# A change to a kernel

A Trainium2 kernel in raw Bass for eight cores. Each change is traced through the code before it is run; then its result is given, and at the end why.

## The inputs

From the reference program:

~~~python
kernel_name = 'mk_adaln_d1_jaxref_r8_4d2b70'
~~~

The reference program's inputs, by name, type and shape, before any split over the cores:

~~~text
L0_attn_x: float32 [8, 512, 128]
L0_attn_Wqkv: float32 [384, 128]
L0_attn_Wg: float32 [16, 128]
L0_attn_bg: float32 [16]
L0_attn_Wb: float32 [16, 128]
L0_attn_bb: float32 [16]
L0_attn_Wout: float32 [128, 128]
L0_ffn_norm1_w: float32 [128]
L0_ffn_norm2_w: float32 [128]
L0_ffn_wq: float32 [128, 128]
L0_ffn_wk: float32 [128, 128]
L0_ffn_wv: float32 [128, 128]
L0_ffn_wo: float32 [128, 128]
L0_ffn_router_w: float32 [128, 8]
L0_ffn_sh_gate: float32 [128, 256]
L0_ffn_sh_up: float32 [128, 256]
L0_ffn_sh_down: float32 [256, 128]
L0_ffn_e_gate: float32 [8, 128, 256]
L0_ffn_e_up: float32 [8, 128, 256]
L0_ffn_e_down: float32 [8, 256, 128]
L0_c: float32 [8, 128]
L0_wmod: float32 [128, 768]
~~~

## The kernel

This version passes the check below. Parts that the changes do not touch are left out, as marked.

~~~python
from contextlib import ExitStack
import concourse.bass as bass
from concourse import mybir
F32 = mybir.dt.float32
BF16 = mybir.dt.bfloat16
F32R = mybir.dt.float32r
ALU = mybir.AluOpType
ACT = mybir.ActivationFunctionType
AX = mybir.AxisListType.X
AXY = mybir.AxisListType.XY
P = 128
def adaln_block(nc, x, c, wmod, w_in, w_out, biases, w_attn, w_rout, norms, w_experts, out):
    T, D = x.shape
    H = (w_in.shape[1] - 3 * D) // 2
    DH = D // H
    NT = T // P
    E = w_rout.shape[1]
    FF = w_experts.shape[2] // 3
    NF = FF // P
    NE = E + 1
    LN_EPS, RMS_EPS, L2_EPS = 1e-5, 1e-6, 1e-12
    SCALE = float(DH) ** -0.5
    assert D == P and NT * P == T
    NSEG = P // H
    L = T // NSEG
    C = DH
    N = L // C
    R = 2 * DH
    HALF = N // 2
    WARM_START = 10
    WARM_H = 4
    WARM_SCORES = 1
    WARM_NORM = 4
    DIAGONALS_AT = 5
    KK_NEAR = 2
    WARM_KK = 2
    FACTORS_AFTER = (0, 0, 1, 1, 2, 1, 1, 2)
    assert sum(FACTORS_AFTER) == C
    NO = 4
    QPART = (0, 0, 0, 1, 1, 2)
    KPART = (0, 1, 2, 0, 1, 0)
    ROWS = DH * len(QPART)
    MROWS = 3
    NP = H // 2
    HT, TPH = T // 2, NT // 2
    NU = 2 * TPH
    PLACED = 3
    GP = 3
    GC = DH + 1
    NM = NE * NF
    LAG = 8
    NGU = 4
    FIRST_WEIGHED = (4, 7)
    WPARTS = 2
    rows_dram = nc.dram_tensor("score_rows", [2, NP - PLACED, 2, DH, len(QPART), T], BF16, kind="Internal").ap()
    comb_dram = nc.dram_tensor("combine_rows", [2, TPH * E, P], F32, kind="Internal").ap()
    top = ExitStack()
    with top:
        def sem(name):
            return top.enter_context(nc.semaphore(name))
        def sb(name, shape, dt=F32, stack=top):
            return stack.enter_context(nc.sbuf_tensor(name, shape, dt))
        psum = top.enter_context(nc.psum_tensor("psum", [P, 8, 512], F32))
        def bank(i):
            return psum[:, i, :]
        x_tok = sb("x_tok", [P, NT, D])
        rows = sb("rows", [P, 4, D])
        ident = sb("ident", [P, P])
# ... lines 69 to 76 left out
        w_in_sb = sb("w_in_sb", [P, 3 * D + 2 * H])
        w_out_sb = sb("w_out_sb", [P, D])
        w_attn_sb = sb("w_attn_sb", [P, 4, D])
        w_rout_sb = sb("w_rout_sb", [P, E])
        norm_w = sb("norm_w", [P, 2])
        place = sb("place", [P, 2, 3, PLACED, P], BF16)
        ones_rows = sb("ones_rows", [P, 1])
        v_ext = sb("v_ext", [P, NT, H, 32])
        rank = sb("rank", [P, TPH, E])
        mpad = sb("mpad", [P, 2, TPH, P], BF16)
        gather = sb("gather", [P, GP, 2, GC])
        oT = sb("oT", [P, T])
        gb_col = sb("gb_col", [P, 1])
        s_x = sem("x_loaded")
        s_w = sem("attention1_weights_loaded")
        s_c = sem("condition_loaded")
        s_wf = sem("ffn_weights_loaded")
        s_we = [sem(f"expert_weights_loaded{i}") for i in range(2)]
        s_const = sem("pool_constants")
        s_ident = sem("identity")
        s_silu = sem("condition_silu")
        s_wide = sem("condition_wide")
        s_mod = sem("modulation_products")
        s_rows = sem("modulation_rows")
        s_gates = sem("modulation_guarded")
        s_cols = sem("modulation_columns")
        s_stats = sem("ln_statistics")
        s_var = sem("ln_variances")
        s_rstd = sem("roots")
        s_xn = sem("x_normalised")
        s_xnT = sem("x_transposed")
        s_hT = sem("h_modulated")
        s_proj = sem("projected")
        s_qkv_act = sem("projection_out_act")
# ... lines 111 to 161 left out
        s_vch = sem("vector_chain")
# ... lines 163 to 165 left out
        with ExitStack() as gdn:
            def gb(name, shape, dt=F32):
                return sb(name, shape, dt, gdn)
# ... lines 169 to 177 left out
            PPS = sum(N * (C - j) * R for j in range(C))
# ... lines 179 to 205 left out
            TB = C * HALF * R * DH
# ... lines 207 to 211 left out
            SS, SD = (NSEG - 1) * DH * DH, (NSEG - 1) * D
# ... lines 213 to 219 left out
            PAIRS, NEAR = pairs_at[C - 1], pairs_at[KK_NEAR]
            kkp = tb1[:, TB - DH * PAIRS:TB].rearrange("p (d c) -> p d c", d=DH)
            kn_psum = bank(0).rearrange("p (d n i) -> p d n i", d=DH, i=C)
            def column(flat, j):
                return flat[:, pairs_at[j]:pairs_at[j + 1]].rearrange("p (n i) -> p n i", n=N)
# ... lines 225 to 236 left out
        def fb(name, shape, dt=F32):
            return sb(name, shape, dt, ffn)
# ... lines 239 to 254 left out
        NX = 4
# ... lines 256 to 258 left out
        after = ex[:, :, :, :].rearrange("p b k t -> p (b k t)")
        SL = max(NGU * HT, 2 * 2 * HT)
        sl = after[:, 0:NGU * HT].rearrange("p (b t) -> p b t", t=HT)
        cb = (cb_first, after[:, SL:SL + E * HT].rearrange("p (e t n) -> p e t n", e=E, n=P))
        NH = 32
# ... lines 264 to 329 left out
        s_wlo = sem("expert_weights_low")
        s_h2hi = sem("h2_high")
        s_h2lo = sem("h2_low")
        s_prod = sem("silu_times_up")
        s_wtd = [sem(f"expert_hidden_weighted{h}") for h in range(2)]
        s_wd = sem("down_weights_loaded")
        s_y0 = sem("residuals_added")
        s_dn = sem("expert_down")
        s_dT = sem("dT_out")
        s_fin = sem("block_out")
        s_st = sem("stored")
        s_normw = sem("norm_weights_scaled")
        NWA, NWF = 3, 3
        turns = [(h, p) for h in range(2) for p in range(NP)]
        NW = len(turns)
        groups = []
        for w, (h, p) in enumerate(turns):
            if p % GP == 0:
                groups.append([])
            groups[-1].append(w)
        group_of = [next(g for g, ws in enumerate(groups) if w in ws) for w in range(NW)]
        contexts_of = [1 + max(group_of[w] for w in range(NW) if turns[w][0] == h) for h in range(2)]
        TAIL = (("context_rows", 1, 4), ("output_projection", 3, 5), ("residual", 4, 5), ("rms", 5, 6),
                ("rms_root", 7, 6), ("rms_scale", 9, 7), ("h2_rows", 10, 10), ("h2_rest", 12, 12),
                ("logits", 12, 11), ("best_logit", 13, 11), ("find_first", 14, 11), ("second_logit", 15, 12),
# ... lines 355 to 357 left out
        LAST_SLOT = max(at for _, at, _ in TAIL)
        FIRST_TAIL = (NP + 2) * NU + 4
        def tail_at(h, slot):
            return [(kind, h, 0) for kind, *at in TAIL if at[h] == slot]
# ... lines 362 to 426 left out
        def released(u):
            reader, kind = readers[u[0]]
            until = order.index((kind, u[1], u[2])) + 1
            kinds = [k for r, k in readers.values() if r is reader]
            return reader, sum(s[0] in kinds for s in order[:until])
        def ring_bank(u):
            return bank(place_of[u] % 3)
        def tiles(h):
            return range(h * TPH, (h + 1) * TPH)
        def half_of(h):
            return slice(h * HT, (h + 1) * HT)
        def head(g):
            return slice(64 * g, 64 * (g + 1))
        block = top.enter_context(nc.Block())
        @block.sync
        def _(sp):
            sp.dma_start(x_tok[:, :, :], x.rearrange("(t p) d -> p t d", p=P)).then_inc(s_x, 16)
            sp.dma_start(w_in_sb[:, :], w_in).then_inc(s_w, 16)
            sp.dma_start(bias_sb[:, :], biases).then_inc(s_w, 16)
            sp.dma_start(w_out_sb[:, :], w_out).then_inc(s_w, 16)
            sp.dma_start(w_attn_sb[:, :, :], w_attn).then_inc(s_wf, 16)
            sp.dma_start(w_rout_sb[:, :], w_rout).then_inc(s_wf, 16)
            sp.dma_start(norm_w[:, :], norms).then_inc(s_wf, 16)
            sp.wait_ge(s_oT, 1)
            for e in range(2):
                sp.dma_start(w_raw[:, e, :], w_experts[:, e, 0:2 * FF]).then_inc(s_we[e], 16)
            def store(i, first, n, part, broadcast, ready, value):
                sp.wait_ge(ready, value)
                src = parts[PLACED * 2 * DH:P, i, part:part + 1, :] if broadcast else parts[PLACED * 2 * DH:P, i, part:part + n, :]
                if broadcast and n > 1:
                    src = src.broadcast_to([P - PLACED * 2 * DH, n, T])
                dst = rows_dram[i].rearrange("p g d r t -> (p g d) r t")
                sp.dma_start(dst[:, first:first + n, :], src).then_inc(s_stored[i], 16)
            store(0, 0, 3, 0, True, s_p1, 1)
            store(1, 5, 1, 0, True, s_p1, 2)
            store(0, 3, 2, 1, True, s_p2, 1)
            store(1, 3, 2, 0, False, s_p2, 2)
            store(0, 5, 1, 2, True, s_p3[0], 1)
            store(1, 0, 3, 0, False, s_p3[1], 1)
            sp.wait_ge(s_rows_set, 1)
            for i in range(2):
                sp.wait_ge(s_stored[i], 16 * 3)
                for g in range(2):
                    dst = (ks if i else qs)[64 * g:64 * g + ROWS, PLACED:NP, :]
                    sp.dma_start(dst, rows_dram[i, :, g].rearrange("p d r t -> (d r) p t")).then_inc(s_spread[i], 16)
            for e in range(2, NE):
                sp.wait_ge(s_wlo, WPARTS * (e - 1))
                sp.dma_start(w_raw[:, e % 2, :], w_experts[:, e, 0:2 * FF]).then_inc(s_we[e % 2], 16)
                if e == 2:
                    sp.dma_start(w_down[:, :, :], w_experts[:, :, 2 * FF:3 * FF]).then_inc(s_wd, 16)
            for h in range(2):
                sp.wait_ge(s_cmT, h + 1)
                sp.dma_start(comb_dram[h], combT[:, :]).then_inc(s_cst, 16)
                sp.wait_ge(s_cst, 16 * (h + 1))
                if h:
                    sp.wait_ge(s_pv, 2 * NW)
                spread = comb_dram[h].rearrange("(t e) n -> e t n", e=E)
                per = E // 4
                for e in range(E):
                    sp.dma_start(cb[h][:, e], spread[e].partition_broadcast(P)).then_inc(s_cld[h][e // per], 16)
            for tt in range(NT):
                sp.wait_ge(s_fin, tt + 1)
                sp.dma_start(out[tt * P:(tt + 1) * P, :], x_tok[:, tt, :]).then_inc(s_st, 16)
            sp.wait_ge(s_st, 16 * NT)
            sp.wait_ge(s_cst, 32)
        @block.gpsimd
        def _(pool):
            done = [0]
            def link(ins):
                done[0] += 1
                ins.then_inc(s_pch, 1)
                pool.wait_ge(s_pch, done[0])
            link(pool.memset(ident[:, :], 0.0))
            link(pool.affine_select(out=ident[:, :], in_=ident[:, :], compare_op=ALU.not_equal, fill=1.0, base=0,
                                    pattern=[[-1, P]], channel_multiplier=1))
            pool.sem_inc(s_ident, 1)
            pool.memset(eps_wide[:, 0, :], LN_EPS).then_inc(s_const, 1)
            pool.memset(eps_wide[:, 1, :], D * RMS_EPS).then_inc(s_const, 1)
# ... lines 505 to 508 left out
            def root(s_from, value, src, small, dst, s_to):
                n = dst.shape[1]
                pool.wait_ge(s_from, value)
                link(pool.tensor_tensor(above[:, 0:n], src, eps_wide[:, small, 0:n], ALU.add))
                pool.tensor_tensor(dst, above[:, 0:n], minus_half[:, 0:n], ALU.pow).then_inc(s_to, 1)
            root(s_var, NT, mv[:, :, 1], 0, rstd[:, :], s_rstd)
            link(pool.memset(head_mask[:, :], 1.0))
            link(pool.affine_select(out=head_mask[:, :], in_=head_mask[:, :], compare_op=ALU.is_ge, fill=0.0, base=0,
                                    pattern=[[-DH, H]], channel_multiplier=1))
            link(pool.affine_select(out=head_mask[:, :], in_=head_mask[:, :], compare_op=ALU.is_ge, fill=0.0, base=DH - 1,
                                    pattern=[[DH, H]], channel_multiplier=-1))
            link(pool.memset(gdiag[:, :, :, :], 0.0))
            link(pool.memset(sprod[:, 1:N, DH:R, :, DH:DH + 1], 0.0))
            link(pool.tensor_copy(rep[:, :, :, :], ident[:, :].rearrange("p (s h) -> p s h", s=NSEG).unsqueeze(3).broadcast_to([P, NSEG, H, DH])))
            pool.sem_inc(s_mask, 1)
            pool.wait_ge(s_gates, 1)
            pool.wait_ge(s_w, 16 * NWA)
            link(pool.tensor_tensor(w_out_sb[:, :], w_out_sb[:, :], rows[:, 0, :], ALU.mult))
            n3 = "p d (n i) -> p n i d"
            q4, k4 = (t[:, :, :].rearrange("p d (n i) -> p d n i", i=C) for t in (qn, kn))
            pool.wait_ge(s_decay, 1)
            pool.tensor_tensor(bdm[:, :, :, :], dm[:, :, :, :], gl[:, 1, :].rearrange("p (n i) -> p n i", i=C).unsqueeze(3).broadcast_to([P, N, C, C]), ALU.mult).then_inc(s_rhs, 1)
            diagonal = gdiag[:, :, :, :].rearrange("p n k r -> p n (k r)")[:, :, DH:DH * R:R + 1]
            pool.tensor_copy(diagonal, gm[:, :, C - 1:C].broadcast_to([P, N, DH])).then_inc(s_gdiag, 1)
            pool.wait_ge(s_kn, 1)
            pool.tensor_tensor(wz[:, :, :, DH:R], kn[:, :, :].rearrange(n3, i=C),
                               bgm[:, :, :].unsqueeze(3).broadcast_to([P, N, C, DH]), ALU.mult).then_inc(s_rhs, 1)
            pool.tensor_tensor(kd[:, :, :, :], kn[:, :, :].rearrange(n3, i=C),
                               dm[:, :, C - 1, :].unsqueeze(3).broadcast_to([P, N, C, DH]), ALU.mult).then_inc(s_kd, 1)
# ... lines 538 to 575 left out
            def split_maxima(w):
                pool.wait_ge(*released(("scores", w, NU - 1)))
                if w >= 2:
                    pool.wait_ge(s_ring, place_of[("maxima", w - 2, 0)] + 1)
                hi, mid, lo = (mpad[:, w % 2].rearrange("p t (g c) -> p t g c", g=2)[:, :, :, ROWS + i] for i in range(MROWS))
                m, a, b = negm[:, w % 2], mrest[:, w % 2, 0], mrest[:, w % 2, 1]
                link(pool.tensor_copy(hi, m))
                link(pool.tensor_tensor(a, m, hi, ALU.subtract))
                link(pool.tensor_copy(mid, a))
                pool.tensor_tensor(lo, a, mid, ALU.subtract).then_inc(s_mpart, 1)
            def maxima_beside(w):
                h, p = turns[w]
                pool.wait_ge(*released(("maxima", w, 0)))
                if p >= PLACED:
                    pool.wait_ge(s_spread[0], 32)
                pool.tensor_tensor(qs[:, p, half_of(h)], mrows[:, w % 2, :], qs[:, p, half_of(h)], ALU.add).then_inc(s_beside, 1)
            def weights_low(e, i):
                pool.wait_ge(s_whi, e + 1)
                piece = slice(i * 2 * FF // WPARTS, (i + 1) * 2 * FF // WPARTS)
                pool.tensor_tensor(w_lo[:, e, piece], w_raw[:, e % 2, piece], w_hi[:, e, piece], ALU.subtract).then_inc(s_wlo, 1)
            def weigh(u):
                h, e = u // NM, u % NM // NF - 1
                if u % NF == 0 and e % (E // 4) == 0:
                    pool.wait_ge(s_cld[h][e // (E // 4)], 16 * (E // 4))
                pool.wait_ge(s_prod, u + 1)
                pool.tensor_tensor(hid[:, u % NH, :], hid[:, u % NH, :], cb[h][:, e].rearrange("p t n -> p (t n)"), ALU.mult).then_inc(s_wtd[h], 1)
            for kind, a, b in order:
# ... lines 603 to 609 left out
                    mine = slice(a * TPH, (a + 1) * TPH)
                    root(s_rms2, (a + 1) * TPH, sums[:, mine], 1, rstd_f[:, mine], s_rms2s)
                elif kind == "block_residual":
                    mine = slice(a * TPH, (a + 1) * TPH)
                    pool.wait_ge(s_x3, (a + 1) * TPH)
                    link(pool.tensor_tensor(t512[:, mine, :], x3[:, mine, :], rows[:, 3, :].unsqueeze(1).broadcast_to([P, TPH, D]), ALU.mult))
                    pool.tensor_tensor(x_tok[:, mine, :], x_tok[:, mine, :], t512[:, mine, :], ALU.add).then_inc(s_y0, 1)
                elif kind == "weigh" and a < NM:
                    weigh(a)
        @block.scalar
        def _(act):
            act.dma_start(c_col[:, :], c).then_inc(s_c, 16)
            act.dma_start(wmod_sb[:, :], wmod).then_inc(s_c, 16)
            act.wait_ge(s_c, 32)
            act.activation(c_silu[:, :], c_col[:, :], ACT.Silu).then_inc(s_silu, 1)
            act.wait_ge(s_mod, 2)
            act.activation(rows[:, :, :].rearrange("p j d -> p (j d)"), bank(0), ACT.Copy).then_inc(s_rows, 1)
            act.wait_ge(s_w, 16 * NWA)
            act.wait_ge(s_cols, 1)
            act.wait_ge(s_xnT, 1)
            act.activation(hT[:, :], bank(2), ACT.Identity, scale=scale_shift[:, 1:2], bias=scale_shift[:, 0:1]).then_inc(s_hT, 1)
            act.activation(pause[:, :], scale_shift[:, 0:1], ACT.Sigmoid)
            act.wait_ge(s_gproj, 1)
            act.activation(gates[:, :, :, :].rearrange("p s g h -> p g s h"),
                           psum[0:L, NSEG - 1, 0:NSEG * 2 * H].rearrange("p (g s h) -> p g s h", g=NSEG, s=2), ACT.Copy).then_inc(s_graw, 1)
            act.wait_ge(s_glanes, 1)
            for i in range(2):
                act.activation(gl[:, i, :], bank(6)[:, i * L:(i + 1) * L], ACT.Sigmoid, bias=bias_sb[:, i:i + 1]).then_inc(s_gates_out, 1)
            for g in (0, 2):
                act.wait_ge(s_proj, g + 1)
                act.activation(qkv[:, :, 2 * g:2 * g + 2, :].rearrange("p s g d -> p g s d"),
                               psum[0:L, 2 * g:2 * g + 2, 0:3 * D].rearrange("p g (s d) -> p g s d", s=3), ACT.Copy).then_inc(s_qkv_act, 1)
            act.activation(pause[:, :], eps_wide[:, 0, 0:1], ACT.Sqrt)
# ... lines 643 to 674 left out
            def by_token_out(turn, g):
                act.wait_ge(s_t1, turn + 1)
                dst = tok16[:, g // 2, :, :, 4 * (g % 2):4 * (g % 2) + 4].rearrange("t s h r -> t r (s h)")
                act.activation(dst, psum[0:L, g, :].rearrange("t (r c) -> t r c", r=4), ACT.Copy).then_inc(s_tok, 1)
# ... lines 679 to 686 left out
            for i in range(2):
                act.wait_ge(s_stats2, 2 * i + 2)
                act.activation(x_tok[:, 2 * i:2 * i + 2, :].rearrange("p t d -> p (t d)"), bank(4 + i)[:, 0:2 * D], ACT.Copy).then_inc(s_x1, 1)
            act.wait_ge(s_wf, 16 * NWF)
            act.activation(norm_w[:, :], norm_w[:, :], ACT.Copy, scale=float(D) ** 0.5).then_inc(s_normw, 1)
            act.wait_ge(s_normw, 1)
            for tt in range(NT):
# ... lines 694 to 696 left out
            act.wait_ge(s_xrT, 2)
            act.activation(hTf[:, 0:T // 2], bank(6)[:, 0:T // 2], ACT.Copy, scale=norm_w[:, 0:1]).then_inc(s_hTf, 1)
            for i in range(2):
                act.wait_ge(s_qk, i + 1)
# ... lines 701 to 704 left out
            def placed_q(p):
                u = ("place_q", p, 0)
                act.wait_ge(s_ring, place_of[u] + 1)
                act.activation(qs[:, p, :], ring_bank(u), ACT.Copy).then_inc(s_rel_act, 1)
            def placed_k(p):
                u = ("place_k", p, 0)
                act.wait_ge(s_ring, place_of[u] + 1)
                own = head(0) if p == 0 else slice(0, P)
                act.activation(ks[own, p, :], ring_bank(u)[own], ACT.Identity, bias=ones_rows[own, 0:1]).then_inc(s_rel_act, 1)
            def maxima_out(w):
                u = ("maxima", w, 0)
                act.wait_ge(s_ring, place_of[u] + 1)
                if w >= 2:
                    act.wait_ge(s_beside, w - 1)
                act.activation(mrows[:, w % 2, :], ring_bank(u)[:, 0:HT], ACT.Copy).then_inc(s_rel_act, 1)
            def exponentials(n):
                act.wait_ge(s_x2, n + 1)
                if n >= NX:
                    act.wait_ge(s_pv, n - NX + 1)
                act.activation(ex[:, n % NX], psum[:, 3 + 2 * (n % 2):5 + 2 * (n % 2), :], ACT.Exp, scale=SCALE).then_inc(s_ex, 1)
            def weighted(g):
                if g == len(groups) - 1:
                    act.activation(pause[:, :], eps_wide[:, 0, 0:1], ACT.Silu)
                act.wait_ge(s_pv, 2 * groups[g][-1] + 2)
                if g >= 2:
                    act.wait_ge(s_ring, place_of[("context", g - 2, 0)] + 1)
                act.activation(ct[:, g % 2, :], bank(7)[:, 0:HT], ACT.Copy).then_inc(s_ct, 1)
            def weights_high(e):
                act.wait_ge(s_we[e % 2], 16 * (e // 2 + 1))
                act.activation(w_hi[:, e, :], w_raw[:, e % 2, :], ACT.Copy).then_inc(s_whi, 1)
            def context_rows_out(h):
                u = ("context_rows", h, 0)
                act.wait_ge(s_ring, place_of[u] + 1)
                act.activation(ctxT[:, half_of(h)], ring_bank(u)[:, 0:HT], ACT.Copy).then_inc(s_rel_act, 1)
            def squares(h):
                for tt in tiles(h):
                    act.wait_ge(s_x3, tt + 1)
                    act.activation(t512[:, tt, :], x3[:, tt, :], ACT.Square, accum_out=sums[:, tt:tt + 1]).then_inc(s_rms2, 1)
            def h2_rows_out(h):
                u = ("h2_rows", h, 0)
                act.wait_ge(s_ring, place_of[u] + 1)
                act.activation(h2T[:, half_of(h)], ring_bank(u)[:, 0:HT], ACT.Copy, scale=norm_w[:, 1:2]).then_inc(s_rel_act, 1)
                act.wait_ge(*released(u))
                act.activation(h2_hi[:, half_of(h)], h2T[:, half_of(h)], ACT.Copy).then_inc(s_h2hi, 1)
            def silu(u):
                act.wait_ge(s_gu, u + 1)
                act.activation(sl[:, u % NGU, :], bank(3 + u % NGU)[:, 0:HT], ACT.Silu).then_inc(s_sl, 1)
            for kind, a, b in order:
# ... lines 753 to 770 left out
                elif kind == "logits_tanh":
                    act.wait_ge(s_lgm, a + 1)
                    act.activation(th[:, 0], lg_less[:, :], ACT.Tanh, scale=0.5).then_inc(s_lge, 1)
                elif kind == "difference_tanh":
                    act.wait_ge(s_dd, a + 1)
                    act.activation(r1[:, 5, :], r1[:, 4, :], ACT.Tanh, scale=0.5).then_inc(s_de, 1)
                elif kind == "silu":
                    silu(a)
                elif kind == "down_out":
                    act.wait_ge(s_dn, (a + 1) * NM)
                    src = ring_bank(second_down) if a else bank(7)
                    act.activation(dT[:, half_of(a)], src[:, 0:HT], ACT.Copy, scale=gb_col[:, 0:1]).then_inc(s_dT, 1)
        @block.vector
        def _(dve):
            count = [0]
            def link(ins):
                count[0] += 1
                ins.then_inc(s_vch, 1)
                dve.wait_ge(s_vch, count[0])
# ... lines 790 to 792 left out
            link(dve.tensor_copy(ident_bf[:, :], ident[:, :]))
            link(dve.tensor_reduce(row_mask[:, :], ident[:, :].rearrange("p (h v) -> p v h", v=DH), AX, ALU.add))
            link(dve.tensor_reduce(ones_rows[:, :], ident[:, :].rearrange("p (g c) -> p g c", g=2)[:, :, ROWS:ROWS + MROWS], AXY, ALU.add))
            quarters = [ident[:, 2 * f * 32:2 * (f + 1) * 32].rearrange("p (g c) -> p g c", g=2)[:, :, 0:GP * GC].rearrange("p g (j c) -> p j g c", j=GP) for f in range(2)]
            link(dve.tensor_tensor(gather[:, :, :, :], quarters[0], quarters[1], ALU.add))
            dve.wait_ge(s_x, 16)
            for tt in range(NT):
                dve.bn_stats(st6[:, tt, :], x_tok[:, tt, :]).then_inc(s_stats, 1)
            dve.wait_ge(s_stats, NT)
            for tt in range(NT):
                dve.bn_aggr(mv[:, tt, :], st6[:, tt, :]).then_inc(s_var, 1)
            dve.wait_ge(s_silu, 1)
            dve.tensor_copy(c_wide[:, :], c_silu[:, 0:1].broadcast_to([P, P])).then_inc(s_wide, 1)
            dve.wait_ge(s_mod, 1)
            link(dve.tensor_copy(scale_shift[:, 0:1], bank(1)[:, 0:1]))
            link(dve.tensor_copy(gb_col[:, :], bank(1)[:, 2:3]))
            dve.tensor_scalar(scale_shift[:, 1:2], bank(1)[:, 1:2], 1.0, None, ALU.add).then_inc(s_cols, 1)
            dve.wait_ge(s_rstd, 1)
            dve.wait_ge(s_var, NT)
            for tt in range(NT):
                dve.tensor_scalar(xn[:, tt, :], x_tok[:, tt, :], mv[:, tt, 0:1], rstd[:, tt:tt + 1], ALU.subtract, ALU.mult).then_inc(s_xn, 1)
            dve.wait_ge(s_rows, 1)
            for g, sign in ((rows[:, 0, :], tmp[:, 0:D]), (rows[:, 3, :], tmp[:, 0:D]), (gb_col[:, :], gb_sign[:, :])):
                link(dve.tensor_scalar(sign, g, 0.0, 2.0, ALU.is_ge, ALU.mult))
                link(dve.scalar_tensor_tensor(g, g, -1.0, g, ALU.mult, ALU.max))
                link(dve.tensor_scalar(g, g, 0.25, None, ALU.max))
                link(dve.scalar_tensor_tensor(g, sign, -1.0, g, ALU.add, ALU.mult))
            link(dve.tensor_scalar(rows[:, 2, :], rows[:, 2, :], 1.0, None, ALU.add))
            dve.sem_inc(s_gates, 1)
            dve.wait_ge(s_gates_out, 2)
            a, bt = (gl[:, i, :].rearrange("p (n i) -> p n i", i=C) for i in range(2))
            flat = dm[:, :, :, :].rearrange("p n i j -> p n (i j)")
            for k in range(1, C):
                link(dve.tensor_tensor(flat[:, :, k * C:C * C:C + 1], flat[:, :, (k - 1) * C:(C - 1) * C:C + 1], a[:, :, k:C], ALU.mult))
            link(dve.tensor_tensor(gm[:, :, :], dm[:, :, :, 0], a[:, :, 0:1].broadcast_to([P, N, C]), ALU.mult))
            link(dve.scalar_tensor_tensor(bgm[:, :, :], gm[:, :, :], -1.0, bt, ALU.mult, ALU.mult))
            dve.sem_inc(s_decay, 1)
            for g in (1, 3):
                dve.wait_ge(s_proj, g + 1)
                dve.tensor_copy(qkv[:, :, 2 * g:2 * g + 2, :].rearrange("p s g d -> p g s d"),
                                psum[0:L, 2 * g:2 * g + 2, 0:3 * D].rearrange("p g (s d) -> p g s d", s=3)).then_inc(s_qkv_dve, 1)
            dve.wait_ge(s_sq, 1)
            link(dve.tensor_reduce(ss[:, 0, :], sq[:, 0].rearrange("p d t -> p t d"), AX, ALU.add))
            link(dve.tensor_scalar(ss[:, 0, :], ss[:, 0, :], L2_EPS * L2_EPS, None, ALU.max))
            dve.sem_inc(s_ss, 1)
            dve.wait_ge(s_lanes, 3)
            link(dve.tensor_tensor(wz[:, :, :, 0:DH], bank(3).rearrange("p (d n i) -> p n i d", d=DH, i=C),
                                   bt.unsqueeze(3).broadcast_to([P, N, C, DH]), ALU.mult))
            dve.sem_inc(s_vz, 1)
            dve.wait_ge(s_norm, 1)
            link(dve.reciprocal(ss[:, 0, :], ss[:, 0, :]))
            link(dve.tensor_tensor(kn[:, :, :], bank(0).rearrange("p (d t) -> p d t", d=DH), ss[:, 0, :].unsqueeze(1).broadcast_to([P, DH, L]), ALU.mult))
            dve.sem_inc(s_kn, 1)
            dve.wait_ge(s_qss, 1)
            link(dve.tensor_scalar(ss[:, 1, :], bank(2)[:, 0:L], L2_EPS * L2_EPS, None, ALU.max))
# ... lines 848 to 861 left out
            def scaled(j):
                summed = bank(5) if j < KK_NEAR else bank(2)
                link(dve.tensor_tensor(column(lm_psum, j), column(summed, j), bdm[:, :, j + 1:C, j], ALU.mult))
# ... lines 865 to 914 left out
            def row_of(j):
                return rows[:, j, :].unsqueeze(1).broadcast_to([P, NT, D])
# ... lines 917 to 928 left out
            for tt in range(NT):
                dve.scalar_tensor_tensor(xf[:, tt, :], t512[:, tt, :], rstd[:, tt:tt + 1], rows[:, 1, :], ALU.mult, ALU.add).then_inc(s_xf, 1)
            dve.wait_ge(s_xf, NT)
            dve.wait_ge(s_rmss, 1)
            for tt in range(NT):
                dve.tensor_scalar(xr[:, tt, :], xf[:, tt, :], rstd_f[:, tt:tt + 1], None, ALU.mult).then_inc(s_xr, 1)
            dve.wait_ge(s_xrT, NT)
            dve.wait_ge(s_normw, 1)
            dve.tensor_scalar(hTf[:, T // 2:T], bank(7)[:, 0:T // 2], norm_w[:, 0:1], None, ALU.mult).then_inc(s_hTf_dve, 1)
            for i in range(2):
                dve.wait_ge(s_p1, i + 1)
# ... lines 940 to 944 left out
            def values_out(j):
                for tt in range(NT):
                    pairs = v_ext[:, tt].rearrange("p (j g) c -> p j g c", g=2)[:, j:NP:GP, :, GC * j:GC * j + DH]
                    dve.tensor_copy(pairs, bank(5).rearrange("p (t j g d) -> p t j g d", t=NT, g=2, d=DH)[:, tt, j:NP:GP]).then_inc(s_v, 1)
# ... lines 949 to 953 left out
            dve.wait_ge(s_ring, place_of[u] + 1)
            dve.tensor_scalar(ks[head(1), 0, :], ring_bank(u)[head(1)], ones_rows[head(1), 0:1], None, ALU.add).then_inc(s_k0, 1)
            values_out(GP - 1)
            def row_maximum(w, i):
                u = ("scores", w, i)
                dve.wait_ge(s_ring, place_of[u] + 1)
                if i == 0 and w >= 2:
                    dve.wait_ge(s_mpart, w - 1)
                dve.tensor_reduce(negm[:, w % 2, i // 2, i % 2:i % 2 + 1], ring_bank(u), AX, ALU.max, negate=True).then_inc(s_rel_dve, 1)
            def context(g):
                u = ("context", g, 0)
                h, first = turns[groups[g][0]]
                n = 2 * len(groups[g])
                dve.wait_ge(s_ring, place_of[u] + 1)
                got = ring_bank(u)[:, 0:TPH * 2 * GP * GC].rearrange("p (t h c) -> p t h c", t=TPH, c=GC)[:, :, 0:n]
                link(dve.reciprocal(rc[:, :, 0:n], got[:, :, :, DH]))
                mine = ctx[:, h * TPH:(h + 1) * TPH, 2 * first * DH:(2 * first + n) * DH]
                link(dve.tensor_tensor(mine.rearrange("p t (h d) -> p t h d", d=DH),
                                       got[:, :, :, 0:DH], rc[:, :, 0:n].unsqueeze(3).broadcast_to([P, TPH, n, DH]), ALU.mult))
                dve.sem_inc(s_rel_dve, 1)
                dve.sem_inc(s_ctx, 1)
            def residual(h):
                u = ("output_projection", h, 0)
                dve.wait_ge(s_ring, place_of[u] + 1)
                for tt in tiles(h):
                    at = tt % TPH * D
                    dve.tensor_tensor(x3[:, tt, :], xf[:, tt, :], ring_bank(u)[:, at:at + D], ALU.add).then_inc(s_x3, 1)
                dve.wait_ge(s_x3, (h + 1) * TPH)
                dve.sem_inc(s_rel_dve, 1)
            def rms_scale(h):
                dve.wait_ge(s_rms2s, h + 1)
                for tt in tiles(h):
                    dve.tensor_scalar(xr[:, tt, :], x3[:, tt, :], rstd_f[:, tt:tt + 1], None, ALU.mult).then_inc(s_xr2, 1)
            def h2_rest(h):
                dve.wait_ge(s_h2hi, h + 1)
                dve.tensor_tensor(h2_lo[:, half_of(h)], h2T[:, half_of(h)], h2_hi[:, half_of(h)], ALU.subtract).then_inc(s_h2lo, 1)
            def wide(i):
                return r1[:, i, :].unsqueeze(2).broadcast_to([P, TPH, E])
            def first_of(pick):
                link(dve.tensor_reduce(r1[:, 1, :], pick, AX, ALU.max))
                link(dve.tensor_tensor(pick, pick, wide(1), ALU.is_equal))
            def best_logit(h):
                u = ("logits", h, 0)
                dve.wait_ge(s_ring, place_of[u] + 1)
                lg = ring_bank(u)[:, 0:TPH * E].rearrange("p (t e) -> p t e", t=TPH)
                link(dve.tensor_reduce(r1[:, 1, :], lg, AX, ALU.max))
                link(dve.tensor_tensor(less, lg, wide(1), ALU.subtract))
                dve.sem_inc(s_rel_dve, 1)
            def find_first():
                link(dve.scalar_tensor_tensor(rt[:, 2], less, 0.0, rank[:, :, :], ALU.is_ge, ALU.mult))
                first_of(rt[:, 2])
            def second_logit():
                link(dve.scalar_tensor_tensor(rt[:, 3], rt[:, 2], -3e38, less, ALU.mult, ALU.add))
                link(dve.tensor_reduce(second, rt[:, 3], AX, ALU.max))
                dve.sem_inc(s_lgm, 1)
            def find_second():
                link(dve.tensor_tensor(rt[:, 4], rt[:, 3], second.unsqueeze(2).broadcast_to([P, TPH, E]), ALU.is_equal))
                link(dve.tensor_tensor(rt[:, 4], rt[:, 4], rank[:, :, :], ALU.mult))
            def halves():
                link(dve.tensor_tensor(rt[:, 0], rt[:, 2], rt[:, 4], ALU.add))
                link(dve.tensor_tensor(rt[:, 1], rt[:, 4], rt[:, 2], ALU.subtract))
                link(dve.tensor_scalar(rt[:, 0], rt[:, 0], 0.5, None, ALU.mult))
            def exponents(h):
                dve.wait_ge(s_lge, h + 1)
                link(dve.tensor_scalar(th[:, 1], th[:, 0], -1.0, 1.0, ALU.mult, ALU.add))
                link(dve.reciprocal(th[:, 1], th[:, 1]))
                link(dve.scalar_tensor_tensor(th[:, 2], th[:, 0], 1.0, th[:, 1], ALU.add, ALU.mult))
            def difference():
                link(dve.tensor_reduce(r1[:, 2, :], th[:, 2, 0:TPH * E].rearrange("p (t e) -> p t e", e=E), AX, ALU.add))
                link(dve.reciprocal(r1[:, 2, :], r1[:, 2, :]))
                link(dve.scalar_tensor_tensor(r1[:, 4, :], th[:, 2, TPH * E:], 1.0, r1[:, 2, :], ALU.subtract, ALU.mult))
                dve.sem_inc(s_dd, 1)
            def combine(h):
                dve.wait_ge(s_de, h + 1)
                link(dve.scalar_tensor_tensor(rt[:, 1], rt[:, 1], 0.5, wide(5), ALU.mult, ALU.mult))
                link(dve.tensor_tensor(comb[:, :, :], rt[:, 0], rt[:, 1], ALU.add))
                dve.sem_inc(s_cm, 1)
            def combine_out(h):
                u = ("combine_rows", h, 0)
                dve.wait_ge(s_ring, place_of[u] + 1)
                if h:
                    dve.wait_ge(s_cst, 16)
                link(dve.tensor_copy(combT[:, :], ring_bank(u)[0:TPH * E, 0:P]))
                dve.sem_inc(s_rel_dve, 1)
                dve.sem_inc(s_cmT, 1)
            def product(u):
                dve.wait_ge(s_sl, u + 1)
                if u >= NH:
                    dve.wait_ge(s_dn, u - NH + 1)
                dve.tensor_tensor(hid[:, u % NH, :], bank(3 + u % NGU)[:, HT:2 * HT], sl[:, u % NGU, :], ALU.mult).then_inc(s_prod, 1)
            def weigh(u):
                h, e = u // NM, u % NM // NF - 1
                if u % NF == 0 and e % (E // 4) == 0:
                    dve.wait_ge(s_cld[h][e // (E // 4)], 16 * (E // 4))
                dve.wait_ge(s_prod, u + 1)
                dve.tensor_tensor(hid[:, u % NH, :], hid[:, u % NH, :], cb[h][:, e].rearrange("p t n -> p (t n)"), ALU.mult).then_inc(s_wtd[h], 1)
            def block_out(h):
                u = ("block_out", h, 0)
                dve.wait_ge(s_y0, h + 1)
                dve.wait_ge(s_ring, place_of[u] + 1)
                for tt in tiles(h):
                    at = tt % TPH * P
                    dve.tensor_tensor(x_tok[:, tt, :], x_tok[:, tt, :], ring_bank(u)[:, at:at + P], ALU.add).then_inc(s_fin, 1)
            for kind, a, b in order:
                if kind == "scores":
# ... lines 1059 to 1088 left out
                    product(a)
                elif kind == "weigh" and a >= NM:
                    weigh(a)
                elif kind == "block_out":
                    block_out(a)
        @block.tensor
        def _(pe):
            def keep_warm(n, dst, rhs):
                for _ in range(n):
                    pe.matmul(dst, ident[:, :], rhs, start=True, stop=True)
            pe.wait_ge(s_ident, 1)
            keep_warm(WARM_START, bank(3)[:, 0:P], ident[:, :])
            pe.wait_ge(s_c, 32)
            pe.wait_ge(s_silu, 1)
            for i, j in enumerate((0, 1, 5)):
                last = pe.matmul(bank(1)[:, i:i + 1], wmod_sb[:, j * D:(j + 1) * D], c_silu[:, 0:1], start=(i == 0), stop=True, skip_group_check=True)
            last.then_inc(s_mod, 1)
            pe.wait_ge(s_wide, 1)
            pe.matmul(bank(0), c_wide[:, :], wmod_sb[:, 2 * D:6 * D], start=True, stop=True).then_inc(s_mod, 1)
            for tt in range(NT):
                pe.wait_ge(s_xn, tt + 1)
                last = pe.transpose(bank(2)[:, tt * P:(tt + 1) * P], xn[:, tt, :], ident[:, :])
            last.then_inc(s_xnT, 1)
            keep_warm(WARM_H, bank(3)[:, 0:P], ident[:, :])
            pe.wait_ge(s_w, 16 * NWA)
            pe.wait_ge(s_rows, 1)
            pe.wait_ge(s_hT, 1)
            for s in range(NSEG):
                last = pe.matmul(psum[0:L, NSEG - 1, s * 2 * H:(s + 1) * 2 * H], hT[:, s * L:(s + 1) * L], w_in_sb[:, 3 * D:3 * D + 2 * H],
                                 start=(s == 0), stop=True, skip_group_check=True)
            last.then_inc(s_gproj, 1)
            for s in range(NSEG):
                if s == 2:
                    pe.wait_ge(s_graw, 1)
                    for i in range(2):
                        last = pe.transpose(bank(6)[:, i * L:(i + 1) * L], gates[:, i].rearrange("p s h -> p (s h)"), ident[0:L, 0:L])
                    last.then_inc(s_glanes, 1)
                if s == 6:
                    pe.wait_ge(s_gates_out, 2)
                last = pe.matmul(psum[0:L, s, 0:3 * D], hT[:, s * L:(s + 1) * L], w_in_sb[:, 0:3 * D], start=True, stop=True)
                if s % 2:
                    last.then_inc(s_proj, 1)
            pe.wait_ge(s_qkv_act, 2)
            pe.wait_ge(s_qkv_dve, 2)
            def lanes_of(b, comp):
                for d in range(DH):
                    src = qkv[:, comp].rearrange("p s (h d) -> p d (s h)", d=DH)[:, d, :]
                    last = pe.transpose(bank(b)[:, d * L:(d + 1) * L], src, ident[0:L, 0:L])
                last.then_inc(s_lanes, 1)
            lanes_of(0, 1)
# ... lines 1139 to 1143 left out
            last.then_inc(s_qss, 1)
            keep_warm(WARM_KK, bank(7), hT[:, :])
            for g, (dst, columns) in enumerate(((bank(5), slice(0, NEAR)), (bank(2), slice(NEAR, PAIRS)))):
                pe.wait_ge(s_kk, g + 1)
# ... lines 1148 to 1152 left out
            def decay_diagonals():
                pe.wait_ge(s_gdiag, 1)
                pe.wait_ge(s_kk, 2)
                pe.wait_ge(s_qraw, 1)
                for f in range(2):
                    pe.matmul(bank(f), ident[:, :], gdiag[:, f * HALF:(f + 1) * HALF].rearrange("p n k r -> p (n k r)"), start=True, stop=False, skip_group_check=True)
# ... lines 1159 to 1164 left out
            def transfer_term(i):
                for f in range(2):
                    pe.wait_ge(s_tb, 2 * i + f + 1)
                    last = pe.matmul(bank(f), ident[:, :], tb[:, f, i].rearrange("p n k r -> p (n k r)"), start=False, stop=(i == C - 1), skip_group_check=True)
                    if i == C - 1:
                        last.then_inc(s_tbs, 1)
            def output_factor(f, j):
                half = slice(f * HALF, (f + 1) * HALF)
                dst = bank(2 + f).rearrange("p (n i r) -> p n i r", n=HALF, r=R)
                pe.wait_ge(s_pp, j + 1)
                if j == 0:
                    pe.wait_ge(s_lm, 1)
                pe.matmul(dst[:, :, j:C, :], ident[:, :], pp[j][:, half], start=(j == 0), stop=False, skip_group_check=True)
                if j == C - 1:
                    pe.wait_ge(s_qg, 1)
                    pe.matmul(dst[:, :, :, DH:R], ident[:, :], qg[:, half], start=False, stop=True, skip_group_check=True).then_inc(s_pps, 1)
# ... lines 1181 to 1187 left out
            def own_outputs(f):
                own = py[:, f * HALF:(f + 1) * HALF].rearrange("p n i r -> p (n i) r")
                pe.wait_ge(s_py, f + 1)
                if f == 0:
                    pe.wait_ge(s_amc, 1)
                dst = bank(4 + f).rearrange("p (t r) -> p t r", r=R)
                pe.matmul(dst[:, :, 0:DH], ident[:, :], own[:, :, 0:DH], start=True, stop=False, skip_group_check=True)
                if f == 0:
                    pe.matmul(dst[:, 0:C, DH:R], ident[:, :], own[:, 0:C, DH:R], start=False, stop=False, skip_group_check=True)
            def outputs(n):
                f, at = n // HALF, n % HALF * C
                dst = bank(4 + f).rearrange("p (t r) -> p t r", r=R)[:, at:at + C, :]
                pe.wait_ge(s_op, n)
                for k in range(DH):
                    last = pe.matmul(dst, ident[:, :], oprod[:, n % NO, k], start=False, stop=(k == DH - 1), skip_group_check=True)
                last.then_inc(s_ops_step, 1)
# ... lines 1204 to 1243 left out
            def by_token(b, lhsT, rhs, n=D):
                for tt in range(NT):
                    last = pe.matmul(bank(b)[:, tt * n:(tt + 1) * n], lhsT[:, tt * P:(tt + 1) * P], rhs, start=(tt == 0), stop=True, skip_group_check=True)
                return last
            pe.wait_ge(s_oT, 1)
            for tt in range(NT):
                dst = bank(4 + tt // 2)[:, tt % 2 * D:(tt % 2 + 1) * D]
                pe.matmul(dst, oT[:, tt * P:(tt + 1) * P], w_out_sb[:, :], start=False, stop=True, skip_group_check=True).then_inc(s_ao, 1)
            pe.wait_ge(s_var2, NT)
            keep_warm(WARM_NORM, bank(2), oT[:, :])
            for tt in range(NT):
                pe.wait_ge(s_xr, tt + 1)
                pe.transpose(bank(6 + tt // 2)[:, tt % 2 * P:(tt % 2 + 1) * P], xr[:, tt, :], ident[:, :]).then_inc(s_xrT, 1)
            pe.wait_ge(s_wf, 16 * NWF)
            pe.wait_ge(s_hTf, 1)
            pe.wait_ge(s_hTf_dve, 1)
# ... lines 1260 to 1262 left out
            def take(u):
                i = place_of[u]
                if i >= 3:
                    pe.wait_ge(*released(ring[i - 3]))
                return ring_bank(u)
            def placement(kind, p):
                i = 0 if kind == "place_q" else 1
                dst = take((kind, p, 0))
                pe.wait_ge(s_p3[i], 1)
                pe.wait_ge(s_place, 1 + GP + 2 * len(QPART))
                for part in range(3):
                    last = pe.matmul(dst, place[:, i, part, p, :], parts[:, i, part, :], start=(part == 0), stop=(part == 2))
                last.then_inc(s_ring, 1)
# ... lines 1276 to 1290 left out
            def maxima(w):
                dst = take(("maxima", w, 0))
                pe.wait_ge(s_mpart, w + 1)
                for tt in range(TPH):
                    last = pe.matmul(dst[:, tt * P:(tt + 1) * P], mpad[:, w % 2, tt, :], ident_bf[:, :], start=(tt == 0), stop=True, skip_group_check=True)
                last.then_inc(s_ring, 1)
# ... lines 1297 to 1325 left out
            def contexts(g):
                dst = take(("context", g, 0))
                pe.wait_ge(s_ct, g + 1)
                n = 2 * GP * GC
                for tt in range(TPH):
                    last = pe.matmul(dst[:, tt * n:(tt + 1) * n], ct[:, g % 2, tt * P:(tt + 1) * P], gather[:, :, :, :].rearrange("p j g c -> p (j g c)"),
                                     start=(tt == 0), stop=True, skip_group_check=True)
                last.then_inc(s_ring, 1)
            def transposed(u, src, h):
                dst = take(u)
                for i, tt in enumerate(tiles(h)):
                    last = pe.transpose(dst[:, i * P:(i + 1) * P], src[:, tt, :], ident[:, :])
                last.then_inc(s_ring, 1)
            def projected(u, lhsT, rhs, h, n):
                dst = take(u)
                for i, tt in enumerate(tiles(h)):
                    last = pe.matmul(dst[:, i * n:(i + 1) * n], lhsT[:, tt * P:(tt + 1) * P], rhs, start=(i == 0), stop=True, skip_group_check=True)
                last.then_inc(s_ring, 1)
            def exactly(dst, w, rhs_hi, rhs_lo, start, stop):
                e, columns = w
                pe.matmul(dst, w_hi[:, e, columns], rhs_hi, start=start, stop=False, skip_group_check=True)
                pe.matmul(dst, w_lo[:, e, columns], rhs_hi, start=False, stop=False, skip_group_check=True)
                return pe.matmul(dst, w_hi[:, e, columns], rhs_lo, start=False, stop=stop, skip_group_check=True)
            def weights(u, which):
                at = which * FF + u % NF * P
                return u % NM // NF, slice(at, at + P)
# ... lines 1352 to 1416 left out
NCORES = 8
def build(nc, shapes):
    args = [nc.dram_tensor(name, shape, F32, kind="ExternalInput").ap() for name, shape in shapes]
    out = nc.dram_tensor("out", shapes[0][1], F32, kind="ExternalOutput").ap()
    adaln_block(nc, *args, out)
def kernel(L0_attn_x, L0_attn_Wqkv, L0_attn_Wg, L0_attn_bg, L0_attn_Wb, L0_attn_bb, L0_attn_Wout,
# ... lines 1423 to 1427 left out
    def arr(a):
        return np.ascontiguousarray(a)
    x = arr(L0_attn_x)
    D = x.shape[2]
    H = L0_attn_Wg.shape[0]
    w_in = arr(np.concatenate([arr(L0_attn_Wqkv), arr(L0_attn_Wg), arr(L0_attn_Wb)], axis=0).T)
    biases = arr(np.tile(np.stack([arr(L0_attn_bg), arr(L0_attn_bb)], axis=1), (P // H, 1)))
# ... lines 1435 to 1451 left out
~~~

## The check

Each version is built for the chip and then run in the instruction-level simulator with its race detector on. The run must end, and the outputs must be finite and agree with the reference within bounds. A version can fail by a data race, a semaphore race, a deadlock, NaN or inf, wrong values, a read of memory that it has not written, or a refusal by the build. The simulator fills memory that was never written with NaN and refuses most reads of bytes that still belong to an earlier tile.

## Change 1, to the kernel above

~~~diff
--- before.py
+++ after.py
@@ -27,8 +27,8 @@
     N = L // C
     R = 2 * DH
     HALF = N // 2
-    WARM_START = 10
-    WARM_H = 4
+    WARM_START = 14
+    WARM_H = 1
     WARM_SCORES = 1
     WARM_NORM = 4
     DIAGONALS_AT = 5
@@ -90,6 +90,8 @@
         s_x = sem("x_loaded")
         s_w = sem("attention1_weights_loaded")
         s_c = sem("condition_loaded")
+        s_wm = sem("modulation_weights_loaded")
+        s_wo = sem("output_weights_loaded")
         s_wf = sem("ffn_weights_loaded")
         s_we = [sem(f"expert_weights_loaded{i}") for i in range(2)]
         s_const = sem("pool_constants")
@@ -339,7 +341,7 @@
         s_fin = sem("block_out")
         s_st = sem("stored")
         s_normw = sem("norm_weights_scaled")
-        NWA, NWF = 3, 3
+        NWA, NWF = 2, 3
         turns = [(h, p) for h in range(2) for p in range(NP)]
         NW = len(turns)
         groups = []
@@ -443,7 +445,8 @@
             sp.dma_start(x_tok[:, :, :], x.rearrange("(t p) d -> p t d", p=P)).then_inc(s_x, 16)
             sp.dma_start(w_in_sb[:, :], w_in).then_inc(s_w, 16)
             sp.dma_start(bias_sb[:, :], biases).then_inc(s_w, 16)
-            sp.dma_start(w_out_sb[:, :], w_out).then_inc(s_w, 16)
+            sp.wait_ge(s_wm, 16)
+            sp.dma_start(w_out_sb[:, :], w_out).then_inc(s_wo, 16)
             sp.dma_start(w_attn_sb[:, :, :], w_attn).then_inc(s_wf, 16)
             sp.dma_start(w_rout_sb[:, :], w_rout).then_inc(s_wf, 16)
             sp.dma_start(norm_w[:, :], norms).then_inc(s_wf, 16)
@@ -522,7 +525,7 @@
             link(pool.tensor_copy(rep[:, :, :, :], ident[:, :].rearrange("p (s h) -> p s h", s=NSEG).unsqueeze(3).broadcast_to([P, NSEG, H, DH])))
             pool.sem_inc(s_mask, 1)
             pool.wait_ge(s_gates, 1)
-            pool.wait_ge(s_w, 16 * NWA)
+            pool.wait_ge(s_wo, 16)
             link(pool.tensor_tensor(w_out_sb[:, :], w_out_sb[:, :], rows[:, 0, :], ALU.mult))
             n3 = "p d (n i) -> p n i d"
             q4, k4 = (t[:, :, :].rearrange("p d (n i) -> p d n i", i=C) for t in (qn, kn))
@@ -619,15 +622,15 @@
         @block.scalar
         def _(act):
             act.dma_start(c_col[:, :], c).then_inc(s_c, 16)
-            act.dma_start(wmod_sb[:, :], wmod).then_inc(s_c, 16)
-            act.wait_ge(s_c, 32)
+            act.dma_start(wmod_sb[:, :], wmod).then_inc(s_wm, 16)
+            act.wait_ge(s_c, 16)
             act.activation(c_silu[:, :], c_col[:, :], ACT.Silu).then_inc(s_silu, 1)
+            act.wait_ge(s_w, 16 * NWA)
+            act.wait_ge(s_xnT, 1)
+            act.wait_ge(s_cols, 1)
+            act.activation(hT[:, :], bank(2), ACT.Identity, scale=scale_shift[:, 1:2], bias=scale_shift[:, 0:1]).then_inc(s_hT, 1)
             act.wait_ge(s_mod, 2)
             act.activation(rows[:, :, :].rearrange("p j d -> p (j d)"), bank(0), ACT.Copy).then_inc(s_rows, 1)
-            act.wait_ge(s_w, 16 * NWA)
-            act.wait_ge(s_cols, 1)
-            act.wait_ge(s_xnT, 1)
-            act.activation(hT[:, :], bank(2), ACT.Identity, scale=scale_shift[:, 1:2], bias=scale_shift[:, 0:1]).then_inc(s_hT, 1)
             act.activation(pause[:, :], scale_shift[:, 0:1], ACT.Sigmoid)
             act.wait_ge(s_gproj, 1)
             act.activation(gates[:, :, :, :].rearrange("p s g h -> p g s h"),
@@ -803,14 +806,15 @@
                 dve.bn_aggr(mv[:, tt, :], st6[:, tt, :]).then_inc(s_var, 1)
             dve.wait_ge(s_silu, 1)
             dve.tensor_copy(c_wide[:, :], c_silu[:, 0:1].broadcast_to([P, P])).then_inc(s_wide, 1)
-            dve.wait_ge(s_mod, 1)
-            link(dve.tensor_copy(scale_shift[:, 0:1], bank(1)[:, 0:1]))
-            link(dve.tensor_copy(gb_col[:, :], bank(1)[:, 2:3]))
-            dve.tensor_scalar(scale_shift[:, 1:2], bank(1)[:, 1:2], 1.0, None, ALU.add).then_inc(s_cols, 1)
             dve.wait_ge(s_rstd, 1)
             dve.wait_ge(s_var, NT)
             for tt in range(NT):
                 dve.tensor_scalar(xn[:, tt, :], x_tok[:, tt, :], mv[:, tt, 0:1], rstd[:, tt:tt + 1], ALU.subtract, ALU.mult).then_inc(s_xn, 1)
+            dve.wait_ge(s_mod, 1)
+            link(dve.tensor_copy(scale_shift[:, 0:1], bank(1)[:, 0:1]))
+            link(dve.tensor_scalar(scale_shift[:, 1:2], bank(1)[:, 1:2], 1.0, None, ALU.add))
+            dve.sem_inc(s_cols, 1)
+            link(dve.tensor_copy(gb_col[:, :], bank(1)[:, 2:3]))
             dve.wait_ge(s_rows, 1)
             for g, sign in ((rows[:, 0, :], tmp[:, 0:D]), (rows[:, 3, :], tmp[:, 0:D]), (gb_col[:, :], gb_sign[:, :])):
                 link(dve.tensor_scalar(sign, g, 0.0, 2.0, ALU.is_ge, ALU.mult))
@@ -1098,20 +1102,19 @@
                     pe.matmul(dst, ident[:, :], rhs, start=True, stop=True)
             pe.wait_ge(s_ident, 1)
             keep_warm(WARM_START, bank(3)[:, 0:P], ident[:, :])
-            pe.wait_ge(s_c, 32)
+            for tt in range(NT):
+                pe.wait_ge(s_xn, tt + 1)
+                last = pe.transpose(bank(2)[:, tt * P:(tt + 1) * P], xn[:, tt, :], ident[:, :])
+            last.then_inc(s_xnT, 1)
+            pe.wait_ge(s_wm, 16)
             pe.wait_ge(s_silu, 1)
             for i, j in enumerate((0, 1, 5)):
                 last = pe.matmul(bank(1)[:, i:i + 1], wmod_sb[:, j * D:(j + 1) * D], c_silu[:, 0:1], start=(i == 0), stop=True, skip_group_check=True)
             last.then_inc(s_mod, 1)
             pe.wait_ge(s_wide, 1)
             pe.matmul(bank(0), c_wide[:, :], wmod_sb[:, 2 * D:6 * D], start=True, stop=True).then_inc(s_mod, 1)
-            for tt in range(NT):
-                pe.wait_ge(s_xn, tt + 1)
-                last = pe.transpose(bank(2)[:, tt * P:(tt + 1) * P], xn[:, tt, :], ident[:, :])
-            last.then_inc(s_xnT, 1)
             keep_warm(WARM_H, bank(3)[:, 0:P], ident[:, :])
             pe.wait_ge(s_w, 16 * NWA)
-            pe.wait_ge(s_rows, 1)
             pe.wait_ge(s_hT, 1)
             for s in range(NSEG):
                 last = pe.matmul(psum[0:L, NSEG - 1, s * 2 * H:(s + 1) * 2 * H], hT[:, s * L:(s + 1) * L], w_in_sb[:, 3 * D:3 * D + 2 * H],
@@ -1123,6 +1126,8 @@
                     for i in range(2):
                         last = pe.transpose(bank(6)[:, i * L:(i + 1) * L], gates[:, i].rearrange("p s h -> p (s h)"), ident[0:L, 0:L])
                     last.then_inc(s_glanes, 1)
+                if s == 0:
+                    pe.wait_ge(s_rows, 1)
                 if s == 6:
                     pe.wait_ge(s_gates_out, 2)
                 last = pe.matmul(psum[0:L, s, 0:3 * D], hT[:, s * L:(s + 1) * L], w_in_sb[:, 0:3 * D], start=True, stop=True)
~~~

### Trace

1. Hunks in order.
 - `WARM_START` 10 to 14, `WARM_H` 4 to 1: counts of dummy matmuls into `bank(3)[:, 0:P]`.
 - New semaphores `s_wm`, `s_wo`.
 - `NWA` 3 to 2: every wait on `16 * NWA` becomes 32.
 - Sync: waits `s_wm >= 16` before the `w_out` load, which now increments `s_wo`.
 - Pool: the `w_out_sb` product waits `s_wo >= 16`.
 - Scalar: `wmod` increments `s_wm`; Silu waits `s_c >= 16`; the `hT` activation (reads bank 2) moves before the `rows` copy (reads bank 0).
 - Vector: the `xn` loop moves before the bank 1 reads; `s_cols` is now raised after `scale_shift`, and the `gb_col` copy from bank 1 follows it.
 - Tensor: the bank 2 transposes move before the bank 1 and bank 0 products; `s_c` wait replaced by `s_wm`; the `s_rows` wait moves inside the projection loop at `s == 0`.

2. Shapes. `D == P` gives D = 128. `head(g)` is 64 rows wide and `ROWS = DH*6` plus `MROWS` = 3 must fit there, so DH is at most 10. `assert sum(FACTORS_AFTER) == C` gives C = 0+0+1+1+2+1+1+2 = 8 = DH. Then H = 16 and NSEG = 128/16 = 8. `bank(2)` as the whole of `hT` is 512 columns, so T = 512, NT = 4 and L = 64. The `s` loop therefore writes banks 0 to 7 in turn, on partitions 0 to 63, columns 0 to 383.

3. DMA semaphores. Does 32 on `s_w` mean both loads landed? Its printed increments are now `w_in` (16) and `bias_sb` (16), so 32 is the full total and no partial count can stand in for it. `s_wm` and `s_wo` each have one DMA and are waited at 16. `s_c` has `c_col` only, waited at 16 before Silu. The Trainium skill's page on DMA says that only the full count means that the data landed, and each wait asks for the full count. This closes.

4. Readers of the moved loads. `wmod_sb` is read by the four modulation matmuls, all after `pe.wait_ge(s_wm, 16)`. `w_out_sb` is multiplied after `pool.wait_ge(s_wo, 16)` and used by the PE after `s_oT`, far down the same chain as before. `bias_sb` is read by the Sigmoid gates on Scalar, after `act.wait_ge(s_w, 16 * NWA)`. Every read has its writer ahead of it.

5. Deadlock in the new order? Vector: `bn_stats`, `bn_aggr`, `c_wide` after `s_silu`, then `s_rstd` from Pool, which needs only `s_var`. It then emits `s_xn` 1 to 4. PE: transposes at `s_xn` 1 to 4, raises `s_xnT`; waits `s_wm`, `s_silu`, raises `s_mod` to 1; waits `s_wide`, raises it to 2. Vector passes `s_mod >= 1` and raises `s_cols`. Scalar passes `s_w`, `s_xnT`, `s_cols`, writes `hT`, then passes `s_mod >= 2` and writes `rows`. PE passes `s_hT`, issues the gate products, then passes `s_rows`. Sync waits on `s_wm`, which the Scalar queue issues with no wait ahead of it. No cycle appears.

6. Is `scale_shift` complete at `s_cols`? Both columns are written through `link`, which increments `s_vch` on the instruction and waits for it. `dve.sem_inc(s_cols, 1)` therefore comes after both completions. The `hT` activation reads finished values.

7. Bank 0. The `rows` copy reads all of bank 0. The projection at s = 0 overwrites it after `if s == 0: pe.wait_ge(s_rows, 1)`, and `s_rows` rides on that copy. The gate products before the wait go to `psum[0:L, NSEG - 1, ...]`, bank 7. Closed by the moved wait.

8. Bank 2. `hT` reads it; s = 2 writes it after `pe.wait_ge(s_hT, 1)`. Bank 3 sees only the dummy matmuls and then s = 3, all on PE; the skill's TensorE page says matmuls start and complete in program order. Bank 6 at s = 6 keeps `s_gates_out >= 2`. These are fine.

9. Bank 1. The writer is PE at s = 1: `pe.matmul(psum[0:L, s, 0:3 * D], ...)`, bank 1, partitions 0 to 63, columns 0 to 383. An earlier reader is `link(dve.tensor_copy(gb_col[:, :], bank(1)[:, 2:3]))`, column 2 on all 128 partitions. Which wait puts the reader first?
 - Before the change this copy was linked ahead of the instruction that raised `s_cols`. Scalar's `s_cols` wait, then `s_hT`, carried the order to PE.
 - After it, Vector's sequence is `dve.sem_inc(s_cols, 1)`, then the `gb_col` copy, then `dve.wait_ge(s_rows, 1)`. The copy increments only `s_vch`, on which its own engine waits.

10. Search for another path from that copy to s = 1. PE's waits up to there are `s_ident`, `s_xn` 1 to 4, `s_wm`, `s_silu`, `s_wide`, `s_w`, `s_hT`, `s_rows`.
 - `s_xn` and `s_wide` come from Vector instructions ahead of the copy.
 - `s_hT` rests on `s_w`, `s_xnT` and `s_cols`; `s_cols` is raised ahead of the copy.
 - `s_rows` rests on `s_mod >= 2`, from PE itself, and on Scalar's earlier work.
 - Vector's next signal to others after the copy is `s_gates`, which goes to Pool's `w_out_sb` product and is not among the PE waits before s = 1. The `s_graw` wait is at s = 2, too late, and also comes from Scalar.
 So nothing orders the read of column 2 before the overwrite.

11. Would elapsed time close it? The copy is a one-column operation, while PE must wait for a 512-column activation, the `rows` copy and the gate products. The read will very probably land first and return the right `gb_col`. That is timing, not an order. The skill's PSUM page also wants two engines kept apart by semaphore per bank and quadrant, and these share bank 1, quadrants 0 and 1.

12. Remaining places. `gb_col` is linked before the sign loop rewrites it, and `rows` is rewritten only after `s_rows`. Two added semaphores are few, though the full list is partly left out. No new operand is unusual for its engine.

13. Weighing: counts, deadlock and values hold. The one fault is the Vector read of `bank(1)[:, 2:3]`, now behind `s_cols`, against the PE projection at s = 1 into the same bank. It is unordered on every schedule, even where values come out right, so the race detector is forecast to report a data race in PSUM.

Verdict before the run: it fails with a data race (chance of passing: 8 in 100).

### Result

The version failed with a data race.

~~~text
PsumBankConflict: PSUM bank conflict (core 0): PE WRITE(psum) and the earlier DVE READ(psum) both use PSUM bank 1, partitions 0-31, and nothing orders them: the earlier instruction is DVE instruction #22 and engine PE is only synchronized with DVE instructions through #21.
Prior Instruction I-963 : DVE TensorCopy out=[dt.float32@gb_col_set:[[1, 128], [1, 1]]] in=[dt.float32@psum_set+514:[[4096, 128], [1, 1]]]  update:S[vector_chain]++1
Current Instruction I-1752 :  PE Matmult out=[dt.float32@psum_set+512:[[4096, 64], [1, 384]]] in=[dt.float32@w_in_sb_set:[[416, 128], [1, 384]], dt.float32@hT_set+64:[[512, 128], [1, 64]]] start_tensor_calc=True stop_tensor_calc=True tile_size=(128, 64) tile_position=(0, 0)  update:S[projected]++1
~~~

## Trying a fix

Step 9 found this: I-963 (DVE #22, `psum_set+514`) is the `gb_col` copy, I-1752 the s = 1 projection from `psum_set+512`; PE knows DVE through #21. PE needs a count raised after the copy; a second `s_cols` increment keeps the first early.

~~~diff
--- before.py
+++ after.py
@@ -816,4 +816,5 @@
             dve.sem_inc(s_cols, 1)
             link(dve.tensor_copy(gb_col[:, :], bank(1)[:, 2:3]))
+            dve.sem_inc(s_cols, 1)
             dve.wait_ge(s_rows, 1)
             for g, sign in ((rows[:, 0, :], tmp[:, 0:D]), (rows[:, 3, :], tmp[:, 0:D]), (gb_col[:, :], gb_sign[:, :])):
@@ -1129,4 +1130,6 @@
                 if s == 0:
                     pe.wait_ge(s_rows, 1)
+                if s == 1:
+                    pe.wait_ge(s_cols, 2)
                 if s == 6:
                     pe.wait_ge(s_gates_out, 2)
~~~

The linked copy completes before `s_cols` reaches 2, and PE waits for 2 before writing bank 1. Scalar's wait for 1 stays safe, because the second increment follows the first on Vector. The copy needs only `s_mod` at 1, already raised by PE, so no cycle arises. What remains is a second race hidden behind this one, perhaps in left-out lines that relied on the moved waits; the printed banks and buffers show none. Chance of passing: 88 in 100.

The patched version passed the check.

The pass confirms that the second `s_cols` increment and the wait for 2 at s = 1 cure the fault; the patched version was not run on a chip. The change stays whole, with `hT` still freed by the first increment. Given up is only the freedom of the s = 1 projection to start before the `gb_col` copy ends. Linking the copy ahead of the first increment would also mend it, at the cost of the earlier `s_cols`.

## Why change 1 failed

The rule that decides the case is stated by the message and by the Trainium skill's PSUM page: two engines on one bank and quadrant must be ordered. Before the change the copy was linked ahead of the instruction that raised `s_cols`, so the chain through Scalar and `s_hT` to PE covered it.

On a chip. An overlap would raise `PSUM_COLLISION` and spoil data. Likely the one-column copy ends long before PE gets through its waits, but whether a chip is ever hit was not run.

The trace in hindsight. Steps 9 and 10 decided it, and both hold in the printed lines. Step 2's DH = 8 is settled too by the row length of `w_in_sb` in the message, as 3·128 + 2·16 = 416. Step 11's timing estimate stays not run. Step 12 rested partly on left-out semaphore declarations.

To carry over. When a PSUM read is moved past the semaphore increment that other engines wait on, check that the engine that next writes the same bank and quadrant still has a wait ahead of its write that can be met only after the read's completion, directly or through other engines. A chain semaphore on which only the reading engine waits does not order another engine by itself.
